# Shortening the prologue: first-group queries and biases made on their own, the full bias table and the constants prepared inside the first round

A Trainium2 kernel in raw Bass, reviewed for correctness before it was run.

## The reference

~~~python
import numpy as np
import jax
import jax.numpy as jnp
def _softmax(x, axis=-1):
    return jax.nn.softmax(x, axis=axis)
def _gelu(x):
    return jax.nn.gelu(x, approximate=True)
def _silu(x):
    return jax.nn.silu(x)
def _sigmoid(x):
    return jax.nn.sigmoid(x)
def _layernorm(x, axis=-1, eps=1e-05):
    m = jnp.mean(x, axis=axis, keepdims=True)
    v = jnp.var(x, axis=axis, keepdims=True)
    return (x - m) / jnp.sqrt(v + eps)
def _scatter_add(tgt, idx, src, axis=0):
    return tgt.at[idx].add(src)
def _segment_sum(src, seg, n):
    return jax.ops.segment_sum(src, seg, n)
kernel_name = 'mk_rec_standalone_d1_rec_r8_e2b2ad'
def setup_inputs(seed: int=0):
    np.random.seed(seed)
    _w = jnp.asarray
    def _rec_inputs():
        import jax
        import jax.numpy as jnp
        _rk = jax.random.key(seed)
        r_query = -0.00154741 + 1.00114 * jax.random.normal(jax.random.fold_in(_rk, 1), (1024, 128), jnp.float32)
        r_keys = -0.00010897 + 0.999902 * jax.random.normal(jax.random.fold_in(_rk, 2), (1024, 200, 128), jnp.float32)
        r_mask = jax.random.randint(jax.random.fold_in(_rk, 3), (1024, 200), 0, 2, jnp.int32)
        return (r_query, r_keys, r_mask)
    r_query, r_keys, r_mask = _rec_inputs()
    def _L0_rec_setup():
        import jax, jax.numpy as jnp
        import numpy as np
        B, N, D = (256, 200, 128)
        H1, H2 = (256, 128)
        key = jax.random.key(seed)
        ks = jax.random.split(key, 6)
        query = jax.random.normal(ks[0], (B, D), dtype=jnp.float32)
        keys = jax.random.normal(ks[1], (B, N, D), dtype=jnp.float32)
        mask = jax.random.randint(ks[2], (B, N), 0, 2, dtype=jnp.int32)
        W1 = jax.random.normal(ks[3], (4 * D, H1), dtype=jnp.float32) / np.sqrt(4 * D)
        b1 = jnp.zeros((H1,), dtype=jnp.float32)
        W2 = jax.random.normal(ks[4], (H1, H2), dtype=jnp.float32) / np.sqrt(H1)
        b2 = jnp.zeros((H2,), dtype=jnp.float32)
        W3 = jax.random.normal(ks[5], (H2, 1), dtype=jnp.float32) / np.sqrt(H2)
        b3 = jnp.zeros((1,), dtype=jnp.float32)
        return {'query': query, 'keys': keys, 'mask': mask, 'W1': W1, 'b1': b1, 'W2': W2, 'b2': b2, 'W3': W3, 'b3': b3}
    _L0_rec_all = _L0_rec_setup()
    _L0_rec_in = {k: v for k, v in _L0_rec_all.items() if k in ('W1', 'b1', 'W2', 'b2', 'W3', 'b3')}
    del _L0_rec_all
    return {'r_query': r_query, 'r_keys': r_keys, 'r_mask': r_mask, 'L0_rec_W1': _L0_rec_in['W1'], 'L0_rec_b1': _L0_rec_in['b1'], 'L0_rec_W2': _L0_rec_in['W2'], 'L0_rec_b2': _L0_rec_in['b2'], 'L0_rec_W3': _L0_rec_in['W3'], 'L0_rec_b3': _L0_rec_in['b3']}
def reference(r_query, r_keys, r_mask, L0_rec_W1, L0_rec_b1, L0_rec_W2, L0_rec_b2, L0_rec_W3, L0_rec_b3):
    import jax
    import jax.numpy as jnp
    def _L0_rec_ref(query, keys, mask, W1, b1, W2, b2, W3, b3):
        import jax, jax.numpy as jnp
        import numpy as np
        B, N, D = (256, 200, 128)
        H1, H2 = (256, 128)
        q = query[:, None, :]
        qe = jnp.broadcast_to(q, keys.shape)
        att_in = jnp.concatenate([qe, keys, qe - keys, qe * keys], axis=-1)
        h = jax.nn.relu(att_in @ W1 + b1)
        h = jax.nn.relu(h @ W2 + b2)
        scores = (h @ W3 + b3)[..., 0]
        mask_bool = mask > 0
        scores = jnp.where(mask_bool, scores, jnp.float32(-10000.0))
        probs = jax.nn.softmax(scores, axis=-1) * mask_bool.astype(scores.dtype)
        denom = probs.sum(axis=-1, keepdims=True)
        probs = jnp.where(denom > 0, probs / jnp.maximum(denom, 1e-12), jnp.zeros_like(probs))
        user_interest = jnp.einsum('bn,bnd->bd', probs, keys)
        return user_interest
    y = _L0_rec_ref(r_query, r_keys, r_mask, L0_rec_W1, L0_rec_b1, L0_rec_W2, L0_rec_b2, L0_rec_W3, L0_rec_b3)
    return y
_drawn_inputs = setup_inputs
def setup_inputs(seed=0):
    import zlib
    import numpy as np
    out = dict(_drawn_inputs(seed))
    spreads = {'L0_rec_b1': (0.0, 0.1), 'L0_rec_b2': (0.0, 0.1)}
    factors = {}
    for name, (base, spread) in spreads.items():
        noise = np.random.default_rng([zlib.crc32(name.encode()), seed]).standard_normal(out[name].shape)
        drawn = base * np.exp(spread * noise) if base else spread * noise
        out[name] = jnp.asarray(drawn.astype(out[name].dtype))
    for name, factor in factors.items():
        out[name] = (out[name] * factor).astype(out[name].dtype)
    return out
~~~

## The kernel before

This version passed the check below.

~~~python
from contextlib import ExitStack
import concourse.bass as bass
from concourse import mybir
F32 = mybir.dt.float32
F32R = mybir.dt.float32r
I32 = mybir.dt.int32
ALU = mybir.AluOpType
ACT = mybir.ActivationFunctionType
AX_X = mybir.AxisListType.X
P = 128
MASKED_SCORE = -10000.0
LEAST_DENOMINATOR = 1e-12
PAIRS = 16
GROUPS_PER_ROUND = 2
ROUND = PAIRS * GROUPS_PER_ROUND
CHUNK = 2
TILE = 32
TILES = P // TILE
SCORED = 16
ROWS = PAIRS // TILES
LAG_LAYER1 = 2
LAG_HIDDEN1 = 2
LAG_SPLIT1 = 3
LAG_LAYER2 = 5
LAG_HIDDEN2 = 5
LAG_SCORE = 6
LAG_SCORES_READ = PAIRS + LAG_SCORE
LAG_TOP = LAG_SCORES_READ + 2
LAG_SUMS = LAG_SCORES_READ + 3
LAG_INVERSE = LAG_SCORES_READ + 4
LAG_VALUES = LAG_SCORES_READ + 4
LAG_PROBS = LAG_SCORES_READ + 5
LAG_SPREAD = LAG_SCORES_READ + 6
LAG_POOL = LAG_SPREAD + 1
MASK_STEP = PAIRS - 2
WEIGHT_BUFS = 4
HIDDEN1_BUFS = 4
HIDDEN2_BUFS = 32
def target_attention_kernel(nc, keys_t, query_t, mask, w1, b1, w2, b2, w3, b3, out):
    n_chunks, _, chunk_columns = keys_t.shape
    n_users = query_t.shape[1]
    N_KEYS = mask.shape[-1] // 2
    H1 = w1.shape[1]
    H2 = w2.shape[1]
    HALVES = H1 // P
    W = 2 * N_KEYS
    N_PAIRS = n_users // 2
    N_GROUPS = N_PAIRS // PAIRS
    GROUP_USERS = 2 * PAIRS
    N_ROUNDS = N_PAIRS // ROUND
    CHUNKS_PER_ROUND = ROUND // CHUNK
    CHUNKS_PER_GROUP = PAIRS // CHUNK
    assert H2 == P and chunk_columns == CHUNK * W and n_chunks * CHUNK == N_PAIRS
    assert N_ROUNDS * ROUND == N_PAIRS
    assert ROUND % HIDDEN1_BUFS == ROUND % HIDDEN2_BUFS == ROUND % WEIGHT_BUFS == PAIRS % TILES == 0
    assert 2 * ROWS <= TILE and SCORED % TILES == PAIRS % SCORED == HIDDEN2_BUFS % SCORED == 0
    with ExitStack() as ctx:
        def sb(name, shape, dt=F32):
            return ctx.enter_context(nc.sbuf_tensor(name, shape, dt))
        def psum(name, shape):
            return ctx.enter_context(nc.psum_tensor(name, shape, F32))
        def sem(name):
            return ctx.enter_context(nc.semaphore(name))
        w1_sb = sb("w1_sb", [P, 4, H1])
        bias_weights = sb("bias_weights", [P, H1])
        w2_sb = sb("w2_sb", [P, HALVES, H2])
        w2_high = sb("w2_high", [P, HALVES, H2], F32R)
        w2_low = sb("w2_low", [P, HALVES, H2], F32R)
        b1_sb = sb("b1_sb", [P, HALVES])
        b2_sb = sb("b2_sb", [P, 1])
        b3_sb = sb("b3_sb", [P, 1])
        w3_window = sb("w3_window", [P, ROWS + TILE])
        selector = sb("selector", [P, ROWS, TILES, P], F32R)
        low_table = sb("low_table", [P, TILES, ROWS])
        minus_low_row = sb("minus_low_row", [P, 1])
        all_queries = sb("all_queries", [P, n_users])
        all_biases = sb("all_biases", [P, N_GROUPS, HALVES, GROUP_USERS])
        keys = sb("keys", [P, ROUND, W])
        user_queries = sb("user_queries", [P, GROUPS_PER_ROUND, GROUP_USERS])
        user_biases = sb("user_biases", [P, GROUPS_PER_ROUND, HALVES, GROUP_USERS])
        user_weights = sb("user_weights", [P, WEIGHT_BUFS, 2, H1])
        hidden1 = sb("hidden1", [P, HIDDEN1_BUFS, HALVES, W])
        hidden1_high = sb("hidden1_high", [P, HIDDEN1_BUFS, HALVES, W], F32R)
        hidden1_low = sb("hidden1_low", [P, HIDDEN1_BUFS, HALVES, W], F32R)
        hidden2 = sb("hidden2", [P, HIDDEN2_BUFS, W])
        selector_f = hidden2[:].rearrange("p b n -> p (b n)")[:, 0:ROWS * TILES * P].rearrange(
            "p (i q m) -> p i q m", i=ROWS, q=TILES)
        mask_int = sb("mask_int", [P, GROUPS_PER_ROUND, W], I32)
        keep = sb("keep", [P, GROUPS_PER_ROUND, W])
        fill = sb("fill", [P, GROUPS_PER_ROUND, W])
        kept_scores = sb("kept_scores", [P, W])
        masked_scores = sb("masked_scores", [P, 2, N_KEYS])
        exps = sb("exps", [P, 2, N_KEYS])
        kept_exps = sb("kept_exps", [P, 2, N_KEYS])
        top = sb("top", [P, 2])
        minus_top = sb("minus_top", [P, 2])
        exp_sum = sb("exp_sum", [P, 2])
        kept_sum = sb("kept_sum", [P, 2])
        denominator = sb("denominator", [P, 2])
        inverse = sb("inverse", [P, 2])
        values = sb("values", [P, 2, N_KEYS])
        values_high = sb("values_high", [P, W], F32R)
        probs = sb("probs", [P, GROUPS_PER_ROUND, W], F32R)
        product = sb("product", [P, 2, 2, N_KEYS])
        pooled = sb("pooled", [P, GROUPS_PER_ROUND, GROUP_USERS])
        layer1_ps = psum("layer1_ps", [P, 2, HALVES, 512])
        layer2_ps = psum("layer2_ps", [P, 512])
        score_ps = psum("score_ps", [P, 512])
        spread_ps = psum("spread_ps", [P, 512])
        key_weights = psum("key_weights", [P, 512])
        w1_loaded = sem("w1_loaded")
        queries_all_loaded = sem("queries_all_loaded")
        consts_loaded = sem("consts_loaded")
        w3_loaded = sem("w3_loaded")
        keys_loaded = [sem(f"keys_loaded{c}") for c in range(CHUNKS_PER_ROUND)]
        queries_loaded = [sem(f"queries_loaded{g}") for g in range(GROUPS_PER_ROUND)]
        biases_loaded = [sem(f"biases_loaded{g}") for g in range(GROUPS_PER_ROUND)]
        mask_loaded = [sem(f"mask_loaded{g}") for g in range(GROUPS_PER_ROUND)]
        out_stored = [sem(f"out_stored{g}") for g in range(GROUPS_PER_ROUND)]
        window_cleared = sem("window_cleared")
        first_weights_ready = sem("first_weights_ready")
        bias_product_done = sem("bias_product_done")
        bias_done = sem("bias_done")
        masks_cleared = sem("masks_cleared")
        selector_step = sem("selector_step")
        selector_ready = sem("selector_ready")
        w2_high_ready = sem("w2_high_ready")
        consts_ready = sem("consts_ready")
        weights_ready = sem("weights_ready")
        layer1_done = sem("layer1_done")
        hidden1_done = sem("hidden1_done")
        high1_done = sem("high1_done")
        low1_done = sem("low1_done")
        layer2_done = sem("layer2_done")
        hidden2_done = sem("hidden2_done")
        scores_done = sem("scores_done")
        spread_done = sem("spread_done")
        pooled_done = sem("pooled_done")
        keep_done = sem("keep_done")
        fill_done = sem("fill_done")
        scores_read = sem("scores_read")
        masked_done = sem("masked_done")
        top_step = sem("top_step")
        exps_done = sem("exps_done")
        sums_step = sem("sums_step")
        values_done = sem("values_done")
        high_probs_done = sem("high_probs_done")
        probs_done = sem("probs_done")
        block = ctx.enter_context(nc.Block())
        def wait(eng, semaphore, value):
            if not isinstance(value, int) or value > 0:
                eng.wait_ge(semaphore, value)
        def rounds(eng, body, lag_in_tail):
            body(0, ROUND, lambda t, lag: t >= lag)
            with eng.Fori(1, N_ROUNDS) as r:
                body(r, ROUND, lambda t, lag: True)
            body(N_ROUNDS, lag_in_tail, lambda t, lag: t < lag)
        def starts_group(t, lag):
            return (t - lag) % PAIRS == 0
        def slot(t, lag, n):
            return (t - lag) % n
        def tile_and_row(at):
            return at % TILES, at // TILES
        def scored(r, t, lag, back=0):
            return r * (ROUND // SCORED) + (t - lag - back) // SCORED + 1
        def spread_bank(r, t, at):
            ahead = isinstance(r, int) and r == N_ROUNDS and t >= LAG_LAYER2
            return layer1_ps[:, at // 2 % 2, at % 2] if ahead else spread_ps
        BIAS_PARTS = 2
        bias_banks = [[layer1_ps[:, 1, h, :] for h in range(HALVES)], [score_ps[:], spread_ps[:]]]
        part_groups = N_GROUPS // BIAS_PARTS
        @block.sync
        def _(sp):
            def load_users(group, g):
                sp.dma_start(user_queries[:, g], all_queries[:, bass.ds(group * GROUP_USERS, GROUP_USERS)]
                             ).then_inc(queries_loaded[g], 16)
                sp.dma_start(user_biases[:, g], all_biases[:, bass.ds(group, 1)].rearrange("p o a b -> p (o a) b")
                             ).then_inc(biases_loaded[g], 16)
            def load_mask(group, g):
                for q in range(TILES):
                    sp.dma_start(mask_int[TILE * q:TILE * q + 2 * ROWS, g],
                                 mask[bass.ds(group, 1), q].rearrange("o p n -> (o p) n")
                                 ).then_inc(mask_loaded[g], 16)
            def load_keys(chunk, c):
                sp.dma_start(keys[:, c * CHUNK:(c + 1) * CHUNK].rearrange("p a b -> p (a b)"),
                             keys_t[bass.ds(chunk, 1)].rearrange("o p n -> (o p) n")).then_inc(keys_loaded[c], 16)
            def store(group, g):
                sp.dma_start(out[bass.ds(group, 1)].rearrange("o p n -> (o p) n"), pooled[:, g]
                             ).then_inc(out_stored[g], 16)
            sp.dma_start(w1_sb[:], w1.rearrange("(a p) h -> p a h", p=P)).then_inc(w1_loaded, 16)
            for c in range(CHUNKS_PER_GROUP):
                load_keys(c, c)
            sp.wait_ge(masks_cleared, 1)
            load_mask(0, 0)
            for c in range(CHUNKS_PER_GROUP, CHUNKS_PER_ROUND):
                load_keys(c, c)
            load_mask(1, 1)
            sp.wait_ge(bias_done, BIAS_PARTS * HALVES)
            for g in range(1, GROUPS_PER_ROUND):
                load_users(g, g)
            with sp.Fori(1, N_ROUNDS) as r:
                for g in range(GROUPS_PER_ROUND):
                    group = r * GROUPS_PER_ROUND + g
                    before = group - GROUPS_PER_ROUND
                    sp.wait_ge(hidden1_done, (before + 1) * PAIRS)
                    sp.wait_ge(weights_ready, (before + 1) * PAIRS)
                    load_users(group, g)
                    sp.wait_ge(keep_done, before + 1)
                    load_mask(group, g)
                    for n in range(CHUNKS_PER_GROUP):
                        c = g * CHUNKS_PER_GROUP + n
                        sp.wait_ge(pooled_done, before * PAIRS + (n + 1) * CHUNK)
                        load_keys(r * CHUNKS_PER_ROUND + c, c)
                    store(before, g)
            for g in range(GROUPS_PER_ROUND):
                group = N_GROUPS - GROUPS_PER_ROUND + g
                sp.wait_ge(pooled_done, (group + 1) * PAIRS)
                store(group, g)
            for g in range(GROUPS_PER_ROUND):
                sp.wait_ge(out_stored[g], 16 * N_ROUNDS)
        @block.gpsimd
        def _(pool):
            nc.gpsimd.memset(mask_int[:], 0).then_inc(masks_cleared, 1)
            nc.gpsimd.memset(selector_f, 0.0)
            nc.gpsimd.memset(low_table[:], 0.0).then_inc(selector_step, 1)
            pool.wait_ge(selector_step, 1)
            rows = [[-1, ROWS], [-TILE, TILES], [0, P]]
            nc.gpsimd.affine_select(out=low_table[:], in_=low_table[:], compare_op=ALU.not_equal, fill=-1.0,
                                    base=-ROWS, pattern=[[-TILE, TILES], [-1, ROWS]], channel_multiplier=1)
            nc.gpsimd.affine_select(out=selector_f, in_=selector_f, compare_op=ALU.not_equal, fill=1.0,
                                    base=0, pattern=rows, channel_multiplier=1).then_inc(selector_step, 1)
            pool.wait_ge(selector_step, 2)
            nc.gpsimd.affine_select(out=selector_f, in_=selector_f, compare_op=ALU.not_equal, fill=1.0,
                                    base=-ROWS, pattern=rows, channel_multiplier=1).then_inc(selector_ready, 1)
            def mask_scores(group, g):
                pool.wait_ge(scores_read, group + 1)
                pool.wait_ge(fill_done, group + 1)
                wait(pool, exps_done, group)
                nc.gpsimd.tensor_tensor(masked_scores[:].rearrange("p s n -> p (s n)"), kept_scores[:], fill[:, g],
                                        ALU.add).then_inc(masked_done, 1)
            def body(r, steps, active):
                first = r * ROUND
                for t in range(steps):
                    if active(t, LAG_SPLIT1):
                        low1(first + (t - LAG_SPLIT1), t)
                    if starts_group(t, LAG_SCORES_READ) and active(t, LAG_SCORES_READ):
                        groups = (t - LAG_SCORES_READ) // PAIRS
                        mask_scores(r * GROUPS_PER_ROUND + groups, groups % GROUPS_PER_ROUND)
            def low1(pair, t):
                b = slot(t, LAG_SPLIT1, HIDDEN1_BUFS)
                pool.wait_ge(high1_done, pair + 1)
                wait(pool, layer2_done, pair - HIDDEN1_BUFS + 1)
                nc.gpsimd.tensor_tensor(hidden1_low[:, b], hidden1[:, b], hidden1_high[:, b].bitcast(F32),
                                        ALU.subtract).then_inc(low1_done, 1)
            rounds(pool, body, LAG_SCORES_READ + 1)
        @block.scalar
        def _(act):
            act.dma_start(all_queries[:], query_t).then_inc(queries_all_loaded, 16)
            for to, src in ((b1_sb[:], b1), (w2_sb[:], w2.rearrange("(a p) h -> p a h", p=P)), (b2_sb[:], b2),
                            (b3_sb[:], b3.to_broadcast([P, 1]))):
                act.dma_start(to, src).then_inc(consts_loaded, 16)
            act.wait_ge(window_cleared, 1)
            for column in (ROWS, 2 * ROWS):
                act.dma_start(w3_window[:, column:column + 1], w3).then_inc(w3_loaded, 16)
            act.wait_ge(consts_loaded, 16 * 4)
            for n in range(BIAS_PARTS):
                for h in range(HALVES):
                    act.wait_ge(bias_product_done, n * HALVES + h + 1)
                    nc.scalar.activation(
                        all_biases[:, n * part_groups:(n + 1) * part_groups, h, :],
                        bias_banks[n][h].rearrange("p (g u) -> p g u", u=GROUP_USERS),
                        ACT.Identity, bias=b1_sb[:, h:h + 1]).then_inc(bias_done, 1)
            act.wait_ge(bias_done, BIAS_PARTS * HALVES)
            def hidden_layer1(pair, t, r):
                b, ps = (t - LAG_HIDDEN1) % HIDDEN1_BUFS, slot(t, LAG_HIDDEN1, 2)
                in_round = (t - LAG_HIDDEN1) % ROUND
                g, at = in_round // PAIRS, in_round % PAIRS
                own_round = r if t >= LAG_HIDDEN1 else r - 1
                very_first = isinstance(own_round, int) and own_round == 0 and g == 0
                biases = all_biases[:, g] if very_first else user_biases[:, g]
                if at == 0 and not very_first:
                    act.wait_ge(biases_loaded[g], (own_round + min(g, 1)) * 16)
                act.wait_ge(layer1_done, pair + 1)
                wait(act, low1_done, pair - HIDDEN1_BUFS + 1)
                for h in range(HALVES):
                    for s in range(2):
                        user = 2 * at + s
                        last = nc.scalar.activation(
                            hidden1[:, b, h, s * N_KEYS:(s + 1) * N_KEYS],
                            layer1_ps[:, ps, h, s * N_KEYS:(s + 1) * N_KEYS],
                            ACT.Relu, bias=biases[:, h, user:user + 1])
                last.then_inc(hidden1_done, 1)
            def high1(pair, t):
                b = slot(t, LAG_SPLIT1, HIDDEN1_BUFS)
                act.wait_ge(hidden1_done, pair + 1)
                wait(act, layer2_done, pair - HIDDEN1_BUFS + 1)
                nc.scalar.copy(hidden1_high[:, b], hidden1[:, b]).then_inc(high1_done, 1)
            def exponentials(group):
                act.wait_ge(top_step, group * 2 + 2)
                wait(act, sums_step, group * 3)
                for s in range(2):
                    last = nc.scalar.activation(exps[:, s], masked_scores[:, s], ACT.Exp,
                                                bias=minus_top[:, s:s + 1], accum_out=exp_sum[:, s:s + 1])
                last.then_inc(exps_done, 1)
            def make_values(group):
                act.wait_ge(sums_step, group * 3 + 3)
                wait(act, probs_done, group)
                for s in range(2):
                    last = nc.scalar.activation(values[:, s], kept_exps[:, s], ACT.Copy, scale=inverse[:, s:s + 1])
                last.then_inc(values_done, 1)
            def body(r, steps, active):
                first = r * ROUND
                for t in range(steps):
                    if active(t, LAG_HIDDEN1):
                        hidden_layer1(first + (t - LAG_HIDDEN1), t, r)
                    if active(t, LAG_SPLIT1):
                        high1(first + (t - LAG_SPLIT1), t)
                    if starts_group(t, LAG_TOP) and active(t, LAG_TOP):
                        exponentials(r * GROUPS_PER_ROUND + (t - LAG_TOP) // PAIRS)
                    if starts_group(t, LAG_VALUES) and active(t, LAG_VALUES):
                        make_values(r * GROUPS_PER_ROUND + (t - LAG_VALUES) // PAIRS)
            rounds(act, body, LAG_VALUES + 1)
        @block.vector
        def _(dve):
            nc.vector.memset(w3_window[:], 0.0).then_inc(window_cleared, 1)
            dve.wait_ge(w1_loaded, 16)
            nc.vector.tensor_tensor(bias_weights[:], w1_sb[:, 0], w1_sb[:, 2], ALU.add)
            nc.vector.tensor_tensor(key_weights[:, 0:H1], w1_sb[:, 1], w1_sb[:, 2], ALU.subtract
                                    ).then_inc(first_weights_ready, 1)
            dve.wait_ge(queries_all_loaded, 16)
            dve.wait_ge(first_weights_ready, 1)
            def finish_constants():
                dve.wait_ge(consts_loaded, 16 * 4)
                nc.vector.tensor_copy(w2_high[:], w2_sb[:]).then_inc(w2_high_ready, 1)
                dve.wait_ge(w2_high_ready, 1)
                nc.vector.tensor_tensor(w2_low[:], w2_sb[:], w2_high[:].bitcast(F32), ALU.subtract)
                dve.wait_ge(selector_ready, 1)
                nc.vector.tensor_reduce(minus_low_row[:], low_table[:].rearrange("p q i -> p (q i)"), AX_X, ALU.add)
                nc.vector.tensor_copy(selector[:], selector_f).then_inc(consts_ready, 1)
            def weights(pair, t, r):
                b = t % WEIGHT_BUFS
                g, at = t // PAIRS, t % PAIRS
                very_first = isinstance(r, int) and g == 0
                queries = all_queries[:, 0:GROUP_USERS] if very_first else user_queries[:, g]
                if at == 0 and not very_first:
                    dve.wait_ge(queries_loaded[g], (r + min(g, 1)) * 16)
                wait(dve, layer1_done, pair - WEIGHT_BUFS + 1)
                for s in range(2):
                    user = 2 * at + s
                    last = nc.vector.scalar_tensor_tensor(
                        out=user_weights[:, b, s], in0=w1_sb[:, 3], scalar=queries[:, user:user + 1],
                        in1=key_weights[:, 0:H1], op0=ALU.mult, op1=ALU.add)
                last.then_inc(weights_ready, 1)
            def hidden_layer2(pair, t, r):
                b = slot(t, LAG_HIDDEN2, HIDDEN2_BUFS)
                dve.wait_ge(layer2_done, pair + 1)
                wait(dve, scores_done, scored(r, t, LAG_HIDDEN2, HIDDEN2_BUFS))
                nc.vector.tensor_scalar(hidden2[:, b], layer2_ps[:, 0:W], b2_sb[:, 0:1], 0.0, ALU.add, ALU.max
                                        ).then_inc(hidden2_done, 1)
            def make_keep(r, g):
                wait(dve, mask_loaded[g], (r + 1) * 16 * TILES)
                nc.vector.tensor_scalar(keep[:, g], mask_int[:, g], 0.0, None, ALU.is_gt).then_inc(keep_done, 1)
            def make_fill(r, g):
                dve.wait_ge(keep_done, r * GROUPS_PER_ROUND + g + 1)
                nc.vector.tensor_scalar(fill[:, g], keep[:, g], -1.0, -MASKED_SCORE, ALU.add, ALU.mult
                                        ).then_inc(fill_done, 1)
            def read_scores(group, g):
                dve.wait_ge(scores_done, (group + 1) * (PAIRS // SCORED))
                wait(dve, masked_done, group)
                nc.vector.scalar_tensor_tensor(out=kept_scores[:], in0=score_ps[:, 0:W], scalar=b3_sb[:, 0:1],
                                               in1=keep[:, g], op0=ALU.add, op1=ALU.mult).then_inc(scores_read, 1)
            def find_top(group, g):
                dve.wait_ge(masked_done, group + 1)
                nc.vector.tensor_reduce(top[:], masked_scores[:], AX_X, ALU.max).then_inc(top_step, 1)
            def negate_top(group, g):
                dve.wait_ge(top_step, group * 2 + 1)
                nc.vector.tensor_scalar(minus_top[:], top[:], -1.0, None, ALU.mult).then_inc(top_step, 1)
            def sums(group, g):
                dve.wait_ge(exps_done, group + 1)
                wait(dve, values_done, group)
                for s in range(2):
                    last = nc.vector.scalar_tensor_tensor(
                        out=kept_exps[:, s], in0=exps[:, s], scalar=1.0, in1=keep[:, g, s * N_KEYS:(s + 1) * N_KEYS],
                        op0=ALU.mult, op1=ALU.mult, accum_out=kept_sum[:, s:s + 1])
                last.then_inc(sums_step, 1)
            def bound_sums(group, g):
                dve.wait_ge(sums_step, group * 3 + 1)
                nc.vector.scalar_tensor_tensor(out=denominator[:], in0=exp_sum[:], scalar=LEAST_DENOMINATOR,
                                               in1=kept_sum[:], op0=ALU.mult, op1=ALU.max).then_inc(sums_step, 1)
            def invert(group, g):
                dve.wait_ge(sums_step, group * 3 + 2)
                nc.vector.reciprocal(inverse[:], denominator[:]).then_inc(sums_step, 1)
            def round_values(group, g):
                dve.wait_ge(values_done, group + 1)
                nc.vector.tensor_copy(values_high[:], values[:].rearrange("p s n -> p (s n)")
                                      ).then_inc(high_probs_done, 1)
            def make_probs(group, g):
                dve.wait_ge(high_probs_done, group + 1)
                wait(dve, spread_done, (group - GROUPS_PER_ROUND + 1) * PAIRS)
                nc.vector.scalar_tensor_tensor(out=probs[:, g], in0=values_high[:].bitcast(F32),
                                               scalar=minus_low_row[:, 0:1],
                                               in1=values[:].rearrange("p s n -> p (s n)"), op0=ALU.mult, op1=ALU.add).then_inc(probs_done, 1)
            def pool_keys(pair, t, r):
                in_round = (t - LAG_POOL) % ROUND
                g, at = in_round // PAIRS, in_round % PAIRS
                if at == 0:
                    wait(dve, out_stored[g], (r + (0 if t >= LAG_POOL else -1)) * 16)
                dve.wait_ge(spread_done, pair + 1)
                wait(dve, pooled_done, pair - 1)
                bank = spread_bank(r, t - (LAG_POOL - LAG_SPREAD), at)
                for s in range(2):
                    user = 2 * at + s
                    last = nc.vector.scalar_tensor_tensor(
                        out=product[:, at % 2, s], in0=keys[:, in_round, s * N_KEYS:(s + 1) * N_KEYS], scalar=1.0,
                        in1=bank[:, s * N_KEYS:(s + 1) * N_KEYS], op0=ALU.mult, op1=ALU.mult,
                        accum_out=pooled[:, g, user:user + 1])
                last.then_inc(pooled_done, 1)
            def softmax_parts(r, t, active, parts):
                for part, lag in parts:
                    if starts_group(t, lag) and active(t, lag):
                        groups = (t - lag) // PAIRS
                        part(r * GROUPS_PER_ROUND + groups, groups % GROUPS_PER_ROUND)
            def body(r, steps, active):
                first = r * ROUND
                for t in range(steps):
                    if active(t, LAG_POOL):
                        pool_keys(first + (t - LAG_POOL), t, r)
                    softmax_parts(r, t, active, ((find_top, LAG_TOP), (bound_sums, LAG_INVERSE),
                                                 (round_values, LAG_PROBS)))
                    if active(t, 0):
                        weights(first + t, t, r)
                        if t % PAIRS == MASK_STEP:
                            make_keep(r, t // PAIRS)
                        if t == 1 and isinstance(r, int):
                            finish_constants()
                    softmax_parts(r, t, active, ((invert, LAG_INVERSE),))
                    if active(t, LAG_HIDDEN2):
                        hidden_layer2(first + (t - LAG_HIDDEN2), t, r)
                    if active(t, 0) and t % PAIRS == MASK_STEP:
                        make_fill(r, t // PAIRS)
                    softmax_parts(r, t, active, ((read_scores, LAG_SCORES_READ), (negate_top, LAG_TOP),
                                                 (sums, LAG_SUMS), (make_probs, LAG_PROBS)))
            rounds(dve, body, LAG_POOL)
        @block.tensor
        def _(pe):
            pe.wait_ge(first_weights_ready, 1)
            pe.wait_ge(queries_all_loaded, 16)
            part_users = n_users // BIAS_PARTS
            for n in range(BIAS_PARTS):
                for h in range(HALVES):
                    nc.tensor.matmul(bias_banks[n][h], bias_weights[:, h * P:(h + 1) * P],
                                     all_queries[:, n * part_users:(n + 1) * part_users],
                                     start=True, stop=True).then_inc(bias_product_done, 1)
            def layer1(pair, t, r):
                b, ps = (t - LAG_LAYER1) % WEIGHT_BUFS, slot(t, LAG_LAYER1, 2)
                in_round = (t - LAG_LAYER1) % ROUND
                if in_round % CHUNK == 0:
                    wait(pe, keys_loaded[in_round // CHUNK], (r + (1 if t >= LAG_LAYER1 else 0)) * 16)
                pe.wait_ge(weights_ready, pair + 1)
                wait(pe, hidden1_done, pair - 1)
                if isinstance(pair, int) and pair == 1:
                    pe.wait_ge(bias_done, BIAS_PARTS * HALVES)
                for h in range(HALVES):
                    for s in range(2):
                        last = nc.tensor.matmul(layer1_ps[:, ps, h, s * N_KEYS:(s + 1) * N_KEYS],
                                                user_weights[:, b, s, h * P:(h + 1) * P],
                                                keys[:, in_round, s * N_KEYS:(s + 1) * N_KEYS],
                                                start=True, stop=True)
                last.then_inc(layer1_done, 1)
            def layer2(pair, t):
                b = slot(t, LAG_LAYER2, HIDDEN1_BUFS)
                parts = [(w, x, h) for h in range(HALVES) for w, x in
                         ((w2_high, hidden1_high), (w2_low, hidden1_high), (w2_high, hidden1_low))]
                pe.wait_ge(low1_done, pair + 1)
                if isinstance(pair, int) and pair == 0:
                    pe.wait_ge(consts_ready, 1)
                wait(pe, hidden2_done, pair)
                for n, (w, x, h) in enumerate(parts):
                    last = nc.tensor.matmul(layer2_ps[:, 0:W], w[:, h], x[:, b, h],
                                            start=(n == 0), stop=(n == len(parts) - 1))
                last.then_inc(layer2_done, 1)
            def score(pair, t, r):
                at_first = (t - LAG_SCORE) % PAIRS - (SCORED - 1)
                if at_first == 0:
                    wait(pe, scores_read, r * GROUPS_PER_ROUND + (t - LAG_SCORE) // PAIRS)
                pe.wait_ge(hidden2_done, pair + 1)
                if isinstance(pair, int) and pair == SCORED - 1:
                    pe.wait_ge(w3_loaded, 16 * 2)
                for n in range(SCORED):
                    q, row = tile_and_row(at_first + n)
                    b = slot(t, LAG_SCORE + SCORED - 1 - n, HIDDEN2_BUFS)
                    last = nc.tensor.matmul(score_ps[TILE * q:TILE * (q + 1), 0:W],
                                            w3_window[:, ROWS - row:ROWS - row + TILE], hidden2[:, b],
                                            start=(row == 0), stop=(row == ROWS - 1))
                last.then_inc(scores_done, 1)
            def spread(pair, t, r):
                in_round = (t - LAG_SPREAD) % ROUND
                g, at = in_round // PAIRS, in_round % PAIRS
                q, row = tile_and_row(at)
                if at == 0:
                    pe.wait_ge(probs_done, r * GROUPS_PER_ROUND + (t - LAG_SPREAD) // PAIRS + 1)
                bank = spread_bank(r, t, at)
                wait(pe, pooled_done, pair if bank is spread_ps else pair - 3)
                nc.tensor.matmul(bank[:, 0:W], selector[:, row, q], probs[:, g], start=True, stop=True
                                 ).then_inc(spread_done, 1)
            def body(r, steps, active):
                first = r * ROUND
                for t in range(steps):
                    if active(t, LAG_LAYER1):
                        layer1(first + (t - LAG_LAYER1), t, r)
                    if active(t, LAG_LAYER2):
                        layer2(first + (t - LAG_LAYER2), t)
                    if active(t, LAG_SPREAD):
                        spread(first + (t - LAG_SPREAD), t, r)
                    if (t - LAG_SCORE) % SCORED == SCORED - 1 and active(t, LAG_SCORE):
                        score(first + (t - LAG_SCORE), t, r)
            rounds(pe, body, LAG_SPREAD)
def kernel(r_query, r_keys, r_mask, L0_rec_W1, L0_rec_b1, L0_rec_W2, L0_rec_b2, L0_rec_W3, L0_rec_b3):
    import numpy as np
    import concourse.bacc as bacc
    from concourse.bass_utils import run_bass_kernel_spmd
    keys = np.asarray(r_keys)
    n_users, n_keys, d = keys.shape
    chunk_users = 2 * CHUNK
    group_users = 2 * PAIRS
    keys_t = keys.reshape(n_users // chunk_users, chunk_users, n_keys, d).transpose(0, 3, 1, 2)
    masks = np.asarray(r_mask).reshape(n_users // group_users, ROWS, TILES, 2 * n_keys).transpose(0, 2, 1, 3)
    masks = np.concatenate([masks, masks], axis=2)
    arrays = {
        "keys_t": keys_t.reshape(n_users // chunk_users, d, chunk_users * n_keys),
        "query_t": np.asarray(r_query).T,
        "mask": masks,
        "w1": np.asarray(L0_rec_W1),
        "b1": np.asarray(L0_rec_b1).reshape(-1, P).T,
        "w2": np.asarray(L0_rec_W2),
        "b2": np.asarray(L0_rec_b2).reshape(P, 1),
        "w3": np.asarray(L0_rec_W3).reshape(P, 1),
        "b3": np.asarray(L0_rec_b3).reshape(1, 1),
    }
    arrays = {name: np.ascontiguousarray(a) for name, a in arrays.items()}
    nc = bacc.Bacc("TRN2", target_bir_lowering=False, num_devices=1)
    args = [nc.dram_tensor(name, a.shape, mybir.dt.from_np(a.dtype), kind="ExternalInput").ap()
            for name, a in arrays.items()]
    out = nc.dram_tensor("out", (n_users // group_users, d, group_users), F32, kind="ExternalOutput").ap()
    target_attention_kernel(nc, *args, out)
    got = run_bass_kernel_spmd(nc, [arrays], core_ids=[0]).results[0]["out"]
    return np.ascontiguousarray(np.asarray(got).transpose(0, 2, 1)).reshape(n_users, d)
~~~

## The change

The kernel used to hold its main loop until all 1024 queries and the whole layer-1 bias table were ready. This version loads only the first group's 32 queries into `user_queries[:, 0]`, makes that group's biases with two small matmuls, and starts the pairs at once. The full table is built at steps 4 and 5 of round 0 through `score_ps` and `spread_ps`, which are idle then. The `w2` split and the selector rounding become separate steps, and the selector's staging area moves to the end of `hidden2`, away from the first pairs' outputs.

~~~diff
--- before.py
+++ after.py
@@ -32,8 +32,11 @@
 LAG_PROBS = LAG_SCORES_READ + 5
 LAG_SPREAD = LAG_SCORES_READ + 6
 LAG_POOL = LAG_SPREAD + 1
 MASK_STEP = PAIRS - 2
+SPLIT_W2_STEP = 2
+BIAS_STEPS = (4, 5)
+SELECTOR_STEP = 7
 WEIGHT_BUFS = 4
 HIDDEN1_BUFS = 4
 HIDDEN2_BUFS = 32
 def target_attention_kernel(nc, keys_t, query_t, mask, w1, b1, w2, b2, w3, b3, out):
@@ -82,9 +85,9 @@
         hidden1 = sb("hidden1", [P, HIDDEN1_BUFS, HALVES, W])
         hidden1_high = sb("hidden1_high", [P, HIDDEN1_BUFS, HALVES, W], F32R)
         hidden1_low = sb("hidden1_low", [P, HIDDEN1_BUFS, HALVES, W], F32R)
         hidden2 = sb("hidden2", [P, HIDDEN2_BUFS, W])
-        selector_f = hidden2[:].rearrange("p b n -> p (b n)")[:, 0:ROWS * TILES * P].rearrange(
+        selector_f = hidden2[:].rearrange("p b n -> p (b n)")[:, HIDDEN2_BUFS * W - ROWS * TILES * P:].rearrange(
             "p (i q m) -> p i q m", i=ROWS, q=TILES)
         mask_int = sb("mask_int", [P, GROUPS_PER_ROUND, W], I32)
         keep = sb("keep", [P, GROUPS_PER_ROUND, W])
         fill = sb("fill", [P, GROUPS_PER_ROUND, W])
@@ -109,8 +112,9 @@
         spread_ps = psum("spread_ps", [P, 512])
         key_weights = psum("key_weights", [P, 512])
         w1_loaded = sem("w1_loaded")
         queries_all_loaded = sem("queries_all_loaded")
+        b1_loaded = sem("b1_loaded")
         consts_loaded = sem("consts_loaded")
         w3_loaded = sem("w3_loaded")
         keys_loaded = [sem(f"keys_loaded{c}") for c in range(CHUNKS_PER_ROUND)]
         queries_loaded = [sem(f"queries_loaded{g}") for g in range(GROUPS_PER_ROUND)]
@@ -118,15 +122,18 @@
         mask_loaded = [sem(f"mask_loaded{g}") for g in range(GROUPS_PER_ROUND)]
         out_stored = [sem(f"out_stored{g}") for g in range(GROUPS_PER_ROUND)]
         window_cleared = sem("window_cleared")
         first_weights_ready = sem("first_weights_ready")
+        first_bias_product_done = sem("first_bias_product_done")
+        first_bias_done = sem("first_bias_done")
         bias_product_done = sem("bias_product_done")
         bias_done = sem("bias_done")
         masks_cleared = sem("masks_cleared")
         selector_step = sem("selector_step")
         selector_ready = sem("selector_ready")
         w2_high_ready = sem("w2_high_ready")
-        consts_ready = sem("consts_ready")
+        w2_ready = sem("w2_ready")
+        selector_rounded = sem("selector_rounded")
         weights_ready = sem("weights_ready")
         layer1_done = sem("layer1_done")
         hidden1_done = sem("hidden1_done")
         high1_done = sem("high1_done")
@@ -165,10 +172,11 @@
             return r * (ROUND // SCORED) + (t - lag - back) // SCORED + 1
         def spread_bank(r, t, at):
             ahead = isinstance(r, int) and r == N_ROUNDS and t >= LAG_LAYER2
             return layer1_ps[:, at // 2 % 2, at % 2] if ahead else spread_ps
-        BIAS_PARTS = 2
-        bias_banks = [[layer1_ps[:, 1, h, :] for h in range(HALVES)], [score_ps[:], spread_ps[:]]]
+        BIAS_PARTS = len(BIAS_STEPS)
+        bias_banks = (score_ps, spread_ps)
+        part_users = n_users // BIAS_PARTS
         part_groups = N_GROUPS // BIAS_PARTS
         @block.sync
         def _(sp):
             def load_users(group, g):
@@ -254,42 +262,48 @@
                                         ALU.subtract).then_inc(low1_done, 1)
             rounds(pool, body, LAG_SCORES_READ + 1)
         @block.scalar
         def _(act):
-            act.dma_start(all_queries[:], query_t).then_inc(queries_all_loaded, 16)
-            for to, src in ((b1_sb[:], b1), (w2_sb[:], w2.rearrange("(a p) h -> p a h", p=P)), (b2_sb[:], b2),
+            act.dma_start(user_queries[:, 0], query_t[:, 0:GROUP_USERS]).then_inc(queries_loaded[0], 16)
+            act.dma_start(b1_sb[:], b1).then_inc(b1_loaded, 16)
+            for to, src in ((w2_sb[:], w2.rearrange("(a p) h -> p a h", p=P)), (b2_sb[:], b2),
                             (b3_sb[:], b3.to_broadcast([P, 1]))):
                 act.dma_start(to, src).then_inc(consts_loaded, 16)
+            act.dma_start(all_queries[:], query_t).then_inc(queries_all_loaded, 16)
             act.wait_ge(window_cleared, 1)
             for column in (ROWS, 2 * ROWS):
                 act.dma_start(w3_window[:, column:column + 1], w3).then_inc(w3_loaded, 16)
-            act.wait_ge(consts_loaded, 16 * 4)
-            for n in range(BIAS_PARTS):
+            act.wait_ge(b1_loaded, 16)
+            for h in range(HALVES):
+                act.wait_ge(first_bias_product_done, h + 1)
+                nc.scalar.activation(user_biases[:, 0, h], layer1_ps[:, 1, h, 0:GROUP_USERS], ACT.Identity,
+                                     bias=b1_sb[:, h:h + 1]).then_inc(first_bias_done, 1)
+            def biases(n):
                 for h in range(HALVES):
                     act.wait_ge(bias_product_done, n * HALVES + h + 1)
                     nc.scalar.activation(
                         all_biases[:, n * part_groups:(n + 1) * part_groups, h, :],
-                        bias_banks[n][h].rearrange("p (g u) -> p g u", u=GROUP_USERS),
+                        bias_banks[h][:, 0:part_users].rearrange("p (g u) -> p g u", u=GROUP_USERS),
                         ACT.Identity, bias=b1_sb[:, h:h + 1]).then_inc(bias_done, 1)
-            act.wait_ge(bias_done, BIAS_PARTS * HALVES)
             def hidden_layer1(pair, t, r):
                 b, ps = (t - LAG_HIDDEN1) % HIDDEN1_BUFS, slot(t, LAG_HIDDEN1, 2)
                 in_round = (t - LAG_HIDDEN1) % ROUND
                 g, at = in_round // PAIRS, in_round % PAIRS
                 own_round = r if t >= LAG_HIDDEN1 else r - 1
-                very_first = isinstance(own_round, int) and own_round == 0 and g == 0
-                biases = all_biases[:, g] if very_first else user_biases[:, g]
-                if at == 0 and not very_first:
-                    act.wait_ge(biases_loaded[g], (own_round + min(g, 1)) * 16)
+                if at == 0:
+                    if isinstance(own_round, int) and own_round == 0 and g == 0:
+                        act.wait_ge(first_bias_done, HALVES)
+                    else:
+                        act.wait_ge(biases_loaded[g], (own_round + min(g, 1)) * 16)
                 act.wait_ge(layer1_done, pair + 1)
                 wait(act, low1_done, pair - HIDDEN1_BUFS + 1)
                 for h in range(HALVES):
                     for s in range(2):
                         user = 2 * at + s
                         last = nc.scalar.activation(
                             hidden1[:, b, h, s * N_KEYS:(s + 1) * N_KEYS],
                             layer1_ps[:, ps, h, s * N_KEYS:(s + 1) * N_KEYS],
-                            ACT.Relu, bias=biases[:, h, user:user + 1])
+                            ACT.Relu, bias=user_biases[:, g, h, user:user + 1])
                 last.then_inc(hidden1_done, 1)
             def high1(pair, t):
                 b = slot(t, LAG_SPLIT1, HIDDEN1_BUFS)
                 act.wait_ge(hidden1_done, pair + 1)
@@ -314,8 +328,10 @@
                     if active(t, LAG_HIDDEN1):
                         hidden_layer1(first + (t - LAG_HIDDEN1), t, r)
                     if active(t, LAG_SPLIT1):
                         high1(first + (t - LAG_SPLIT1), t)
+                    if isinstance(r, int) and r == 0 and t in BIAS_STEPS:
+                        biases(BIAS_STEPS.index(t))
                     if starts_group(t, LAG_TOP) and active(t, LAG_TOP):
                         exponentials(r * GROUPS_PER_ROUND + (t - LAG_TOP) // PAIRS)
                     if starts_group(t, LAG_VALUES) and active(t, LAG_VALUES):
                         make_values(r * GROUPS_PER_ROUND + (t - LAG_VALUES) // PAIRS)
@@ -326,30 +342,29 @@
             dve.wait_ge(w1_loaded, 16)
             nc.vector.tensor_tensor(bias_weights[:], w1_sb[:, 0], w1_sb[:, 2], ALU.add)
             nc.vector.tensor_tensor(key_weights[:, 0:H1], w1_sb[:, 1], w1_sb[:, 2], ALU.subtract
                                     ).then_inc(first_weights_ready, 1)
-            dve.wait_ge(queries_all_loaded, 16)
             dve.wait_ge(first_weights_ready, 1)
-            def finish_constants():
-                dve.wait_ge(consts_loaded, 16 * 4)
+            def split_w2():
+                dve.wait_ge(consts_loaded, 16 * 3)
                 nc.vector.tensor_copy(w2_high[:], w2_sb[:]).then_inc(w2_high_ready, 1)
                 dve.wait_ge(w2_high_ready, 1)
-                nc.vector.tensor_tensor(w2_low[:], w2_sb[:], w2_high[:].bitcast(F32), ALU.subtract)
+                nc.vector.tensor_tensor(w2_low[:], w2_sb[:], w2_high[:].bitcast(F32), ALU.subtract
+                                        ).then_inc(w2_ready, 1)
+            def round_selector():
                 dve.wait_ge(selector_ready, 1)
                 nc.vector.tensor_reduce(minus_low_row[:], low_table[:].rearrange("p q i -> p (q i)"), AX_X, ALU.add)
-                nc.vector.tensor_copy(selector[:], selector_f).then_inc(consts_ready, 1)
+                nc.vector.tensor_copy(selector[:], selector_f).then_inc(selector_rounded, 1)
             def weights(pair, t, r):
                 b = t % WEIGHT_BUFS
                 g, at = t // PAIRS, t % PAIRS
-                very_first = isinstance(r, int) and g == 0
-                queries = all_queries[:, 0:GROUP_USERS] if very_first else user_queries[:, g]
-                if at == 0 and not very_first:
-                    dve.wait_ge(queries_loaded[g], (r + min(g, 1)) * 16)
+                if at == 0:
+                    dve.wait_ge(queries_loaded[g], (r + 1) * 16)
                 wait(dve, layer1_done, pair - WEIGHT_BUFS + 1)
                 for s in range(2):
                     user = 2 * at + s
                     last = nc.vector.scalar_tensor_tensor(
-                        out=user_weights[:, b, s], in0=w1_sb[:, 3], scalar=queries[:, user:user + 1],
+                        out=user_weights[:, b, s], in0=w1_sb[:, 3], scalar=user_queries[:, g, user:user + 1],
                         in1=key_weights[:, 0:H1], op0=ALU.mult, op1=ALU.add)
                 last.then_inc(weights_ready, 1)
             def hidden_layer2(pair, t, r):
                 b = slot(t, LAG_HIDDEN2, HIDDEN2_BUFS)
@@ -396,11 +411,11 @@
                                       ).then_inc(high_probs_done, 1)
             def make_probs(group, g):
                 dve.wait_ge(high_probs_done, group + 1)
                 wait(dve, spread_done, (group - GROUPS_PER_ROUND + 1) * PAIRS)
-                nc.vector.scalar_tensor_tensor(out=probs[:, g], in0=values_high[:].bitcast(F32),
-                                               scalar=minus_low_row[:, 0:1],
-                                               in1=values[:].rearrange("p s n -> p (s n)"), op0=ALU.mult, op1=ALU.add).then_inc(probs_done, 1)
+                nc.vector.scalar_tensor_tensor(
+                    out=probs[:, g], in0=values_high[:].bitcast(F32), scalar=minus_low_row[:, 0:1],
+                    in1=values[:].rearrange("p s n -> p (s n)"), op0=ALU.mult, op1=ALU.add).then_inc(probs_done, 1)
             def pool_keys(pair, t, r):
                 in_round = (t - LAG_POOL) % ROUND
                 g, at = in_round // PAIRS, in_round % PAIRS
                 if at == 0:
@@ -430,10 +445,12 @@
                     if active(t, 0):
                         weights(first + t, t, r)
                         if t % PAIRS == MASK_STEP:
                             make_keep(r, t // PAIRS)
-                        if t == 1 and isinstance(r, int):
-                            finish_constants()
+                        if isinstance(r, int) and t == SPLIT_W2_STEP:
+                            split_w2()
+                        if isinstance(r, int) and t == SELECTOR_STEP:
+                            round_selector()
                     softmax_parts(r, t, active, ((invert, LAG_INVERSE),))
                     if active(t, LAG_HIDDEN2):
                         hidden_layer2(first + (t - LAG_HIDDEN2), t, r)
                     if active(t, 0) and t % PAIRS == MASK_STEP:
@@ -443,13 +460,17 @@
             rounds(dve, body, LAG_POOL)
         @block.tensor
         def _(pe):
             pe.wait_ge(first_weights_ready, 1)
-            pe.wait_ge(queries_all_loaded, 16)
-            part_users = n_users // BIAS_PARTS
-            for n in range(BIAS_PARTS):
+            pe.wait_ge(queries_loaded[0], 16)
+            for h in range(HALVES):
+                nc.tensor.matmul(layer1_ps[:, 1, h, 0:GROUP_USERS], bias_weights[:, h * P:(h + 1) * P],
+                                 user_queries[:, 0], start=True, stop=True).then_inc(first_bias_product_done, 1)
+            def bias_products(n):
+                pe.wait_ge(queries_all_loaded, 16)
                 for h in range(HALVES):
-                    nc.tensor.matmul(bias_banks[n][h], bias_weights[:, h * P:(h + 1) * P],
+                    wait(pe, bias_done, (n - 1) * HALVES + h + 1)
+                    nc.tensor.matmul(bias_banks[h][:, 0:part_users], bias_weights[:, h * P:(h + 1) * P],
                                      all_queries[:, n * part_users:(n + 1) * part_users],
                                      start=True, stop=True).then_inc(bias_product_done, 1)
             def layer1(pair, t, r):
                 b, ps = (t - LAG_LAYER1) % WEIGHT_BUFS, slot(t, LAG_LAYER1, 2)
@@ -458,9 +479,9 @@
                     wait(pe, keys_loaded[in_round // CHUNK], (r + (1 if t >= LAG_LAYER1 else 0)) * 16)
                 pe.wait_ge(weights_ready, pair + 1)
                 wait(pe, hidden1_done, pair - 1)
                 if isinstance(pair, int) and pair == 1:
-                    pe.wait_ge(bias_done, BIAS_PARTS * HALVES)
+                    pe.wait_ge(first_bias_done, HALVES)
                 for h in range(HALVES):
                     for s in range(2):
                         last = nc.tensor.matmul(layer1_ps[:, ps, h, s * N_KEYS:(s + 1) * N_KEYS],
                                                 user_weights[:, b, s, h * P:(h + 1) * P],
@@ -472,9 +493,9 @@
                 parts = [(w, x, h) for h in range(HALVES) for w, x in
                          ((w2_high, hidden1_high), (w2_low, hidden1_high), (w2_high, hidden1_low))]
                 pe.wait_ge(low1_done, pair + 1)
                 if isinstance(pair, int) and pair == 0:
-                    pe.wait_ge(consts_ready, 1)
+                    pe.wait_ge(w2_ready, 1)
                 wait(pe, hidden2_done, pair)
                 for n, (w, x, h) in enumerate(parts):
                     last = nc.tensor.matmul(layer2_ps[:, 0:W], w[:, h], x[:, b, h],
                                             start=(n == 0), stop=(n == len(parts) - 1))
@@ -485,8 +506,9 @@
                     wait(pe, scores_read, r * GROUPS_PER_ROUND + (t - LAG_SCORE) // PAIRS)
                 pe.wait_ge(hidden2_done, pair + 1)
                 if isinstance(pair, int) and pair == SCORED - 1:
                     pe.wait_ge(w3_loaded, 16 * 2)
+                    pe.wait_ge(bias_done, BIAS_PARTS * HALVES)
                 for n in range(SCORED):
                     q, row = tile_and_row(at_first + n)
                     b = slot(t, LAG_SCORE + SCORED - 1 - n, HIDDEN2_BUFS)
                     last = nc.tensor.matmul(score_ps[TILE * q:TILE * (q + 1), 0:W],
@@ -507,8 +529,10 @@
                 first = r * ROUND
                 for t in range(steps):
                     if active(t, LAG_LAYER1):
                         layer1(first + (t - LAG_LAYER1), t, r)
+                    if isinstance(r, int) and r == 0 and t in BIAS_STEPS:
+                        bias_products(BIAS_STEPS.index(t))
                     if active(t, LAG_LAYER2):
                         layer2(first + (t - LAG_LAYER2), t)
                     if active(t, LAG_SPREAD):
                         spread(first + (t - LAG_SPREAD), t, r)
~~~

## The check

The check is the build for the chip, then a run in the instruction-level simulator with its race detector on. The run must end, and the outputs must be finite and agree with the reference within bounds. The ways it can end:

A. it passes
B. a data race: two accesses to the same memory (SBUF, PSUM or DRAM) that nothing orders, a PSUM bank conflict among them
C. a semaphore race: a wait that different increments can meet, or an increment or clear that is not ordered with a wait and can change what the wait sees
D. deadlock or hang: instructions wait on each other for ever, whether the build finds the cycle, the simulator stops, or the run times out
E. NaN or inf turns up in an output or on the way
F. wrong values: finite, but they differ from the reference by more than the check allows
G. a read of memory that was never written or still holds another tile's data, or an access out of bounds
H. the build refuses the kernel: no space, an operand or instruction that the hardware rules do not allow, or a check of the builder such as low-precision accumulation
I. the chip stops the program with an error

## The review, before the run

The sizes are 512 pairs, 32 groups, 16 rounds, W = 400 and HALVES = 2.

**Trips.** The tail calls `body(N_ROUNDS, ...)` with an int `r`. `split_w2` and `round_selector` sit under `if active(t, 0)`, which is false there. The bias steps test `r == 0`. Each therefore runs once.

**`queries_loaded[0]`.** Two queues now increment it: ACT once in the prologue, then SP once per loop trip. DVE waits for `(r + 1) * 16`: 16 from ACT, 32 from SP at r = 1. Group 1 gets 16 from SP's prologue, then 32. SP's r = 1 load follows `hidden1_done` ≥ 16 and `weights_ready` ≥ 16. Those lie behind PE's and DVE's waits for 16 and behind their reads of the old queries, so no wait can be met by the wrong increment.

**`user_biases[:, 0]`.** ACT writes it and waits `first_bias_done` ≥ 2 before the first Relu. From r = 1, `biases_loaded[0]` ≥ r*16 matches SP's count. SP overwrites it only after `hidden1_done` covers the group.

**Bank pair `layer1_ps[:, 1]`.** PE writes the small products and ACT reads each half after `first_bias_product_done`. Pair 1 is the first to reuse these banks and waits `first_bias_done` ≥ 2. Pair 0 uses the other two banks.

**`score_ps` and `spread_ps`.**
- Part 0 needs no wait, since its values are -1 and 0.
- Part 1 waits `bias_done` ≥ 1 for half 0 and ≥ 2 for half 1, which is exactly ACT's read of that bank.
- The first score (t = 21, pair 15) waits `bias_done` ≥ 4. The first spread (t = 28) follows it in PE order.
- Each product is 512 fp32 columns, one bank, and opens with `start=True`.

**`all_queries` and `all_biases`.** SP waits `bias_done` ≥ 4. This lies behind PE's `queries_all_loaded` wait and all four table writes. DVE no longer reads `all_queries`.

**Deadlock.**
- PE at t = 4 runs layer1(2) before `bias_products(0)`. ACT at t = 4 needs only that and the products.
- PE at t = 5 runs layer1(3), which needs `hidden1_done` ≥ 2 from ACT's t = 3. It then needs `bias_done` 1 and 2 from ACT's t = 4.
- ACT at t = 5 needs `layer1_done` ≥ 4 and products 3 and 4, all from PE's t = 5. No cycle appears.
- DVE's t = 16 wait on `queries_loaded[1]` depends on SP and on bias work from t = 5.

**`selector_f` inside `hidden2`.** It covers elements 10752 to 12799, that is, the end of buffer 26 through buffer 31. DVE writes buffers 0 and 1 before the t = 7 copy, with no overlap. Buffer 26 is written at t = 31. Its `layer2_done` wait passes through PE's `hidden2_done` ≥ 26, which comes after the selector copy. The Pool writes are ordered by `selector_ready`.

**`selector_rounded`.** Nothing waits on it, so this place deserves the least trust. PE reads `selector` in `spread` after `probs_done` ≥ 1. DVE increments that in `make_probs` (t = 27), long after the copy at t = 7 in the same queue. The passing version relied on the same in-order completion: `bias_weights` has no increment of its own and is covered by `first_weights_ready` on the next instruction. `minus_low_row` is covered by DVE's own `high_probs_done` wait.

**Constants.** `consts_loaded` now has three DMAs and DVE waits 48 at t = 2. `b2_sb` and `b3_sb` are read later on the same engine. `b1_sb` has its own `b1_loaded`, waited before ACT's first use. `w2_ready` on the `w2_low` write also covers `w2_high`, and PE waits for it at pair 0.

**Shapes and numerics.** Each bias output `[P, 16, 32]` matches the bank's rearranged view. The arithmetic and F32R producers are unchanged. SBUF and PSUM use is unchanged, and only a few semaphores are added.

What remains is whether the detector objects to a semaphore fed by two DMA queues or to the indirect cover of `selector`.

A 0.88, B 0.04, C 0.03, D 0.01, E 0.005, F 0.015, G 0.01, H 0.01, I 0.00.

Forecast: A.

## The result

The version passed the check.

## Which parts matter

Each of these was run through the same check:

- the change without its part at lines 265 to 291 (from `act.wait_ge(consts_loaded, 16 * 4)`) of the kernel before: was refused by the build ("ValueError: Input dims and shape must have the same length. input_dims = [["p"], ["g", "u"]], input_shape = [512] /   line 565, in kernel: target_attention_kernel(nc, *args, out) /   line 264, in target_attention_kernel: @block.scalar")

## Why

**What the run settles.** The full change built, ran to the end with the race detector on and agreed with the reference. The one run with a part left out was refused by the build. With the old ACT text restored, `bias_banks[n][h]` indexes the new pair `(score_ps, spread_ps)`. It therefore picks a tensor and then one partition of it, which gives the `input_shape = [512]` in the message. This shows that the new bank layout and the new `biases(n)` belong together. It says nothing about ordering. That variant would also have kept `act.wait_ge(consts_loaded, 16 * 4)` against three DMAs, 48 against 64, but the build stopped first (not run).

The rest is read from the code.

**Borrowed PSUM banks.**
- Each of `score_ps` and `spread_ps` is written twice with bias products.
- The second write is held by `wait(pe, bias_done, (n - 1) * HALVES + h + 1)`. For n = 1 this is 1 and then 2, exactly ACT's reads of those two banks.
- The first score comes at t = 21, for pair 15, and waits `bias_done` for 4. The first spread comes at t = 28 on the same engine, after that wait.
- Without the wait in `score`, the order would rest on ACT's queue: its bias reads at t = 4 and 5 stand before the Relus whose `hidden1_done` counts PE waits for before t = 21 (not run).

**The first group's bias banks.** The small products use `layer1_ps[:, 1]`. Pair 0 uses slot 0. Pair 1 is the first to reuse slot 1 and waits `first_bias_done` for `HALVES`.

**Counts on `queries_loaded[0]`.** ACT's prologue DMA adds the first 16, and DVE now waits `(r + 1) * 16`. SP adds its next 16 only after `hidden1_done` and `weights_ready` reach 16. Both depend on the first load being complete, so two loads never fill the count together. Keeping the old `(r + min(g, 1)) * 16` would have let round 1 pass on the prologue's increment and possibly read stale queries (not run).

**Relocated selector staging.** `selector_f` holds 2048 elements and now starts at 10752, inside buffer 26. Hidden layer 2 writes buffer 0 at t = 5 and buffer 1 at t = 6, and the selector is copied at t = 7. At the old place, elements 0 to 2047, those two writes would have destroyed selector data before the copy (not run). Buffer 26 is first written at t = 31 by the same engine, behind a wait that passes through `hidden2_done` 26.

**Split constants.** `w2_ready` sits on the last instruction of the split, and PE waits for it before pair 0's layer 2. `selector_rounded` has no waiter. PE's first read of `selector` is held by `probs_done` 1, which DVE raises in `make_probs` at t = 27, after the copy at t = 7. The earlier version used the same form: `w2_low` had no increment and was covered by `consts_ready` on a later DVE instruction.

**Deadlock.** On PE, layer1 of pair 2 and `bias_products(0)` stand at t = 4, before `bias_products(1)` at t = 5. On ACT, `biases(0)` stands at t = 4, before `biases(1)` at t = 5. PE's wait at t = 5 needs ACT's t = 4, which needs only PE's t = 4 and earlier work, so no cycle forms.

**Not settled.** No run removes a single wait. Which of these lines the detector would have missed, and whether the prologue became faster, are not shown.

## On a chip

The pass leaves open the run time and the real overlap of the prologue's DMAs with the first pairs, since no timing is shown. It also leaves open, on silicon, the cover of `selector` and `bias_weights` by a later VectorE increment; the Trainium skill's PSUM page says that VectorE's queue is strict FIFO and that engine-attached increments fire on completion, but no chip run is shown.

## The review in hindsight

The forecast was right. The deciding step was to put numbers on the borrowed banks: "Part 1 waits `bias_done` ≥ 1 for half 0 and ≥ 2 for half 1, which is exactly ACT's read of that bank", followed by the first score at t = 21 waiting for 4.

The same counting cleared `queries_loaded[0]`, which two queues now feed. It also placed the moved `selector_f` against the steps at which `hidden2` buffers 0, 1 and 26 are first written.

The review named `selector_rounded`, which has no waiter, as the least trusted place. It closed that by finding the indirect order through `probs_done` and a precedent in the passing version. It cited `bias_weights`; the nearer precedent is `w2_low`, which the earlier kernel left to `consts_ready`.

Its closing doubts, the semaphore fed by two queues and the indirect cover of `selector`, did not make the check fail. No real flaw shows in the argument.

## What to carry to other kernels

When set-up work moves from a prologue into the first trips of a pipelined loop, list every buffer and PSUM bank it borrows. For each, find the first step at which the main work touches it and the wait that stands between. When a load moves to another queue but keeps its semaphore, recount the waits for every round and check that the next load cannot start before the earlier one is complete; the Trainium skill's DMA page warns that two DMAs in flight on one semaphore can satisfy a wait too early. When a name such as a bank table changes shape, change every user of it together, as the refused build showed.
